# A change to a kernel

A Trainium2 kernel in raw Bass. Each change is traced through the code before it is run; then its result is given, and at the end why.

## The inputs

From the reference program:

~~~python
kernel_name = 'mk_recurrent_d2_jaxref_r8_2af2d1'
~~~

The reference program's inputs, by name, type and shape:

~~~text
L0_attn_x: float32 [8, 512, 128]
L0_attn_Wq: float32 [128, 128]
L0_attn_bq: float32 [128]
L0_attn_Wk: float32 [128, 128]
L0_attn_bk: float32 [128]
L0_attn_Wv: float32 [128, 128]
L0_attn_bv: float32 [128]
L0_attn_Wp: float32 [128, 128]
L0_attn_bp: float32 [128]
L0_ffn_gate_w: float32 [128, 8]
L0_ffn_w_gate: float32 [8, 128, 256]
L0_ffn_w_up: float32 [8, 128, 256]
L0_ffn_w_down: float32 [8, 256, 128]
L0_ffn_ws_gate: float32 [128, 256]
L0_ffn_ws_up: float32 [128, 256]
L0_ffn_ws_down: float32 [256, 128]
L1_attn_Wq: float32 [256, 128]
L1_attn_Wk: float32 [256, 128]
L1_attn_Wv: float32 [128, 128]
L1_attn_Wo: float32 [128, 128]
L1_ffn_cn_w1: float32 [128, 128]
L1_ffn_cn_b1: float32 [128]
L1_ffn_cn_w2: float32 [128, 64]
L1_ffn_cn_b2: float32 [64]
L1_ffn_cn_w3: float32 [64, 32]
L1_ffn_cn_b3: float32 [32]
L1_ffn_cn_w4: float32 [32, 1]
L1_ffn_cn_b4: float32 [1]
L1_ffn_gc_w1: float32 [128, 64]
L1_ffn_gc_b1: float32 [64]
L1_ffn_gc_w2: float32 [64, 32]
L1_ffn_gc_b2: float32 [32]
L1_ffn_gc_w3: float32 [32, 1]
L1_ffn_gc_b3: float32 [1]
L1_ffn_adaptive_range: float32 [1]
~~~

## The kernel

This version passes the check below. Parts that the changes do not touch are left out, as marked.

~~~python
from contextlib import ExitStack
import numpy as np
import concourse.bass as bass
from concourse import mybir
F32 = mybir.dt.float32
BF16 = mybir.dt.bfloat16
F32R = mybir.dt.float32r
U32 = mybir.dt.uint32
ALU = mybir.AluOpType
ACT = mybir.ActivationFunctionType
AX_X = mybir.AxisListType.X
P = 128
C = 128
B, T = 8, 512
TT = T // P
NT = B * TT
H, DH = 16, 8
DQ1 = 16
GH = 4
NG = H // GH
STRIP = P // GH
NCOMP = C + H
STEPS = NG * TT
PAIRS = ((0, 0), (0, 1), (1, 0), (1, 1), (0, 2), (2, 0))
KROWS = 96
HALVES = ((0, 0), (0, 1), (1, 0))
HROWS = DH * len(HALVES)
EPS_LN = 1e-5
EXPERTS, DFF = 8, 256
CHUNKS = DFF // P
EPS_L1 = 1e-12
def wait(engine, semaphore, count):
    if isinstance(count, int) and count <= 0:
        return
    engine.wait_ge(semaphore, count)
def shape_constants():
    ident = np.eye(P, dtype=np.float32)
    tri = np.triu(np.ones((P, P), np.float32))
    ones = np.ones((P, P), np.float32)
    sel = np.zeros((P, NG, NCOMP), np.float32)
    for g in range(NG):
        for j in range(GH):
            for d in range(DH):
                sel[STRIP * j + d, g, (GH * g + j) * DH + d] = 1.0
            sel[STRIP * j + DH, g, C + GH * g + j] = 1.0
    pairs = np.zeros((P, 2, NCOMP), np.float32)
    for j in range(GH):
        for c in range(NG):
            h, at = GH * j + c, STRIP * j + (DH + 1) * (c % 2)
            for d in range(DH):
                pairs[at + d, c // 2, h * DH + d] = 1.0
            pairs[at + DH, c // 2, C + h] = 1.0
# ... lines 53 to 61 left out
    return np.concatenate([ident, tri, ones, sel.reshape(P, -1), twist, lower, pairs.reshape(P, -1)], axis=1)
CONST_COLS = 3 * P + NG * NCOMP + P + EXPERTS * EXPERTS
def build_program(nc, io):
    with ExitStack() as whole:
        def keep(name, shape, dt=F32):
            return whole.enter_context(nc.sbuf_tensor(name, shape, dt))
        S = {}
        S["bank"] = [whole.enter_context(nc.psum_tensor(f"bank{i}", [P, T], F32)) for i in range(2)]
        S["quad"] = whole.enter_context(nc.psum_tensor("quad", [P, 4, T], F32))
# ... lines 71 to 74 left out
        for name, n in (("ident", P), ("tri", P), ("ones", P), ("sel", NG * NCOMP), ("twist", P), ("lower", EXPERTS * EXPERTS)):
            S[name] = S["const"][:, o:o + n]
            o += n
        S["x"] = keep("x_tok", [P, NT, C])
        S["xnT"] = keep("xnT", [C, B * T])
        S["s"] = keep("s_tok", [P, NT, C])
        S["wT"] = keep("wT", [C, 4 * C])
        S["bqk"] = keep("bqk", [C, 2])
        S["bv"] = keep("bv", [C, 1])
        S["bp"] = keep("bp", [P, C])
        S["w1T"] = keep("w1T", [C, 6 * C])
        for name, a, b in (("wq1T", 0, 2), ("wk1T", 2, 4), ("wv1T", 4, 5), ("wo1T", 5, 6)):
            S[name] = S["w1T"][:, a * C:b * C]
        S["gate"] = keep("gate", [C, EXPERTS])
# ... lines 89 to 97 stand in the diff
        coupling(nc, io, S)
        attention1(nc, io, S)
def prepare_weights(nc, io, S):
    names = ("Wq", "Wk", "Wv", "Wp")
    with ExitStack() as ctx:
        def sb(name, shape, dt=F32):
            return ctx.enter_context(nc.sbuf_tensor(name, shape, dt))
        def sem(name):
            return ctx.enter_context(nc.semaphore(name))
# ... lines 107 to 111 left out
        scaled = sb("w_scaled", [P, 4, C])
# ... lines 113 to 115 left out
        small = sem("w_small_loaded")
        signed = sem("w_signed")
        summed = sem("w_summed")
        meaned = sem("w_meaned")
        differed = sem("w_differed")
        rebuilt = sem("w_rebuilt")
# ... lines 122 to 127 stand in the diff
            sp.dma_start(S["const"][:, :], io["shape_constants"][:, 0:CONST_COLS]).then_inc(loaded, 16)
            for n, name in enumerate(names):
                if n >= 2:
                    sp.dma_start(w[:, n, :], io["L0_attn_" + name]).then_inc(loaded, 32)
                    continue
                for f in range(GH):
                    rows = slice(STRIP * f, STRIP * (f + 1))
                    sp.dma_start(w[rows, n, :], io["L0_attn_" + name][rows, :].rearrange("(h d) c -> d h c", d=DH))\
                      .then_inc(loaded, 16)
                    sp.dma_start(S["bqk"][rows, n:n + 1],
                                 io["L0_attn_bq" if n == 0 else "L0_attn_bk"][rows].rearrange("(h d o) -> d h o", d=DH, o=1),
                                 allow_slow_non_contiguous=True)\
                      .then_inc(small, 16)
            sp.dma_start(S["gate"][:, :], io["L0_ffn_gate_w"]).then_inc(small, 16)
            sp.dma_start(S["bv"][:, :], io["L0_attn_bv"].rearrange("(c o) -> c o", o=1)).then_inc(small, 16)
            sp.dma_start(S["bp"][:, :], io["L0_attn_bp"].rearrange("(o c) -> o c", o=1).broadcast_to([P, C])).then_inc(small, 16)
            for n, name in enumerate(("Wq", "Wk")):
                for k in range(2):
                    src = io["L1_attn_" + name][k * P:(k + 1) * P, :].rearrange("(h d) c -> d h c", d=DQ1)
                    sp.dma_start(w1[:, 2 * n + k, :], src).then_inc(loaded1, 16)
            for n, name in enumerate(("Wv", "Wo")):
                sp.dma_start(w1[:, 4 + n, :], io["L1_attn_" + name]).then_inc(loaded1, 16)
# ... lines 150 to 160 stand in the diff
            act.activation(sign[:, :, :], w[:, :, :], ACT.Sign).then_inc(signed, 1)
            act.wait_ge(turned, 1)
            act.activation(S["w1T"][:, 0:T], S["quad"][:, 0, :], ACT.Copy)
            act.activation(S["w1T"][:, T:], S["quad"][:, 1, 0:2 * P], ACT.Copy)
            act.wait_ge(turned, 2)
            act.activation(S["wT"][:, :], S["misc"][:, :], ACT.Copy).then_inc(copied, 1)
        @block.vector
        def _(dve):
            dve.wait_ge(loaded, 16 * 13)
            dve.tensor_reduce(alpha[:, 0:4], w[:, :, :], AX_X, ALU.add, apply_absolute_value=True).then_inc(summed, 1)
            dve.wait_ge(signed, 1)
            dve.tensor_tensor(diff[:, :, :], sign[:, :, :], w[:, :, :], ALU.subtract).then_inc(differed, 1)
            dve.wait_ge(summed, 1)
            dve.tensor_scalar(alpha[:, 4:8], alpha[:, 0:4], 1.0 / C, None, ALU.mult).then_inc(meaned, 1)
            dve.wait_ge(differed, 1)
            dve.tensor_tensor(binary[:, :, :], w[:, :, :], diff[:, :, :], ALU.add).then_inc(rebuilt, 1)
            dve.wait_ge(rebuilt, 1)
            dve.wait_ge(meaned, 1)
            dve.tensor_tensor(scaled[:, :, :], binary[:, :, :], alpha[:, 4:8, None].broadcast_to([P, 4, C]), ALU.mult).then_inc(multiplied, 1)
        @block.tensor
        def _(pe):
            pe.wait_ge(loaded, 16 * 13)
            pe.wait_ge(loaded1, 16 * 6)
            for n in range(6):
                last = pe.transpose(S["quad"][:, n // 4, (n % 4) * P:(n % 4 + 1) * P], w1[:, n, :], S["ident"])
            last.then_inc(turned, 1)
            pe.wait_ge(multiplied, 1)
            for n in range(4):
                last = pe.transpose(S["misc"][:, n * P:(n + 1) * P], scaled[:, n, :], S["ident"])
            last.then_inc(turned, 1)
def layer_norm(nc, io, S, tag, loaded):
    x, xnT = S["x"], S["xnT"]
    with ExitStack() as ctx:
        def sb(name, shape, dt=F32):
            return ctx.enter_context(nc.sbuf_tensor(f"{tag}_{name}", shape, dt))
        def sem(name):
            return ctx.enter_context(nc.semaphore(f"{tag}_{name}"))
        xc = sb("normalised", [P, NT, C])
        stats = sb("stats", [P, NT, 6])
        mean_var = sb("mean_var", [P, NT, 2])
        vare = sb("vare", [P, NT])
        std = sb("std", [P, NT])
        rstd = sb("rstd", [P, NT])
        measured = sem("measured")
        joined = sem("joined")
        shifted = sem("shifted")
        rooted = sem("rooted")
        inverted = sem("inverted")
        scaled = sem("scaled")
# ... lines 210 to 212 left out
        def tiles(c):
            return slice(TT * c, TT * (c + 1))
        @block.vector
        def _(dve):
            for c in range(B + 1):
                if c < B:
                    if loaded is not None:
                        dve.wait_ge(loaded[c], 16)
                    for t in range(TT * c, TT * (c + 1)):
                        last = dve.bn_stats(out=stats[:, t, :], in_=x[:, t, :])
                    last.then_inc(measured, 1)
                if c >= 1:
                    dve.wait_ge(rooted, c)
                    dve.reciprocal(rstd[:, tiles(c - 1)], std[:, tiles(c - 1)]).then_inc(inverted, 1)
                if c < B:
                    dve.wait_ge(measured, c + 1)
                    for t in range(TT * c, TT * (c + 1)):
                        last = dve.bn_aggr(out=mean_var[:, t, :], in_=stats[:, t, :])
                    last.then_inc(joined, 1)
                    dve.wait_ge(joined, c + 1)
                    dve.tensor_scalar(vare[:, tiles(c)], mean_var[:, tiles(c), 1], EPS_LN, None, ALU.add).then_inc(shifted, 1)
                if c >= 1:
                    dve.wait_ge(inverted, c)
                    for t in range(TT * (c - 1), TT * c):
                        last = dve.tensor_scalar(xc[:, t, :], x[:, t, :], mean_var[:, t, 0:1], rstd[:, t:t + 1],
                                                 ALU.subtract, ALU.mult)
                    last.then_inc(scaled, 1)
        @block.scalar
        def _(act):
            def store(c):
                act.wait_ge(turned, c + 1)
                act.activation(xnT[:, T * c:T * (c + 1)], S["bank"][c % 2][:, :], ACT.Copy).then_inc(stored, 1)
            for c in range(B):
                act.wait_ge(shifted, c + 1)
                act.activation(std[:, tiles(c)], vare[:, tiles(c)], ACT.Sqrt).then_inc(rooted, 1)
                if c >= 2:
                    store(c - 2)
            store(B - 2)
            store(B - 1)
        @block.tensor
        def _(pe):
            for c in range(B):
                pe.wait_ge(scaled, c + 1)
                if c >= 2:
                    pe.wait_ge(stored, c - 1)
                for t in range(TT):
                    last = pe.transpose(S["bank"][c % 2][:, t * P:(t + 1) * P], xc[:, TT * c + t, :], S["ident"])
                last.then_inc(turned, 1)
def attention0(nc, io, S):
    scale = DH ** -0.5
    with ExitStack() as ctx:
        def sb(name, shape, dt=F32):
            return ctx.enter_context(nc.sbuf_tensor("a0_" + name, shape, dt))
        def sem(name):
            return ctx.enter_context(nc.semaphore("a0_" + name))
        full = [sb(f"full{i}", [P, T]) for i in range(2)]
        parts = [sb(f"parts{i}", [P, 2, T], F32R) for i in range(2)]
        qs, ks = ([S[name][i // 2][:, 8 * (i % 2):8 * (i % 2) + 8, :].rearrange("p h t -> p (h t)").bitcast(F32)
                   .rearrange("p (c t) -> p c t", c=NG) for i in range(4)] for name in ("qs", "ks"))
        va = [sb(f"va{i}", [P, TT, H, STRIP]) for i in range(2)]
        probs = sb("probs", [P, 8, T])
        osb = [sb(f"osb{i}", [P, 2, T]) for i in range(2)]
        nmax = [sb(f"nmax{i}", [P, P]) for i in range(2)]
        nparts = sb("nparts", [DQ1, 2, P], F32R)
        rden = sb("rden", [P, 2, 2, H])
        yn = sb("yn", [P, TT, C])
        yT = sb("yT", [C, T])
        E = EXPERTS
# ... lines 281 to 290 stand in the diff
        n_high = sem("n_high")
        av_mm, o_read = sem("av_mm"), sem("o_read")
        gate_mm, bias_mm, bias_done = sem("gate_mm"), sem("bias_mm"), sem("bias_done")
        zeroed, filled = sem("zeroed"), sem("filled")
        rec = sem("rec")
        route_step, r_exponents = sem("route_step"), sem("route_exponents")
        sel, sel_in = sb("sel", [P, 2 * NCOMP]), sem("sel_in")
        av = S["av"]
        wT = S["wT"]
        score_banks = (S["bank"][0], S["bank"][1], S["misc"])
        block = ctx.enter_context(nc.Block())
# ... lines 302 to 309 stand in the diff
            return m // TT, m % TT
        units = []
        for s in range(-AHEAD, LAST):
            if s + AHEAD < LAST:
                units.append(("max", s + AHEAD, 0))
            if (s + AHEAD) % TT == 0 and TT <= s + AHEAD <= LAST:
# ... lines 316 to 323 left out
        row_no = {u: n for n, u in enumerate(units)}
        cols = [("qk", 0, 0), ("qk", 0, 1), ("v", 0, 0), ("qk", 1, 0), ("qk", 1, 1)]
        for s in range(LAST):
            b, t = s // 16, s % 16
            cols += [("s", s, j) for j in range(GH)]
            if t == 4 and b >= 1:
                cols.append(("y", b - 1, 0))
            if t in (5, 6) and b + 2 < B:
                cols.append(("qk", b + 2, t - 5))
            if t == 9 and b + 1 < B:
                cols.append(("v", b + 1, 0))
        cols.append(("y", B - 1, 0))
        col_no = {u: n for n, u in enumerate(cols)}
        def row_slot(n):
# ... lines 338 to 359 stand in the diff
                for i in range(2):
                    for j in range(GH):
# ... lines 362 to 388 stand in the diff
        @block.tensor
        def _(pe):
            def q_k(b, op):
                n = col_no["qk", b, op]
                wait(pe, col_free, n - 2)
                pe.matmul(col_bank(n)[:, :], wT[:, op * C:(op + 1) * C], S["xnT"][:, T * b:T * (b + 1)], start=True, stop=True)\
                  .then_inc(col_mm, 1)
            def values(b):
                n = col_no["v", b, 0]
                wait(pe, col_free, n - 2)
                for t in range(TT):
                    last = pe.matmul(col_bank(n)[:, C * t:C * (t + 1)], S["xnT"][:, T * b + t * P:T * b + (t + 1) * P],
                                     wT[:, 2 * C:3 * C], start=True, stop=True)
                last.then_inc(col_mm, 1)
            def gates():
                for t in range(NT):
                    last = pe.matmul(av[:, EXPERTS * t:EXPERTS * (t + 1)], S["xnT"][:, t * P:(t + 1) * P], S["gate"][:, :],
                                     start=True, stop=True)
                last.then_inc(gate_mm, 1)
            def output_bias():
                pe.matmul(S["quad"][:, 2, 0:C], S["bv"][:, 0:1].broadcast_to([C, P]), wT[:, 3 * C:4 * C],
                          start=True, stop=True).then_inc(bias_mm, 1)
            def maxima(m, i):
                n = row_no["max", m, i]
# ... lines 413 to 419 stand in the diff
                    at = slice(STRIP * r, STRIP * r + HROWS)
                    last = pe.matmul(row_slot(n)[:, k, :], qs[b % 4][at, c, qt * P:(qt + 1) * P].bitcast(F32R),
                                     ks[b % 4][at, c, :].bitcast(F32R), start=True, stop=True)
                last.then_inc(row_mm, 1)
            def turn(quad):
                n = row_no["turn", quad, 0]
                wait(pe, row_free, max(n - 1, row_no["max", TT * quad + TT - 1, 1] + 1))
                pe.transpose(row_slot(n)[:, 0, 0:P], nmax[quad % 2][:, :], S["ident"]).then_inc(row_mm, 1)
            def score(s, j):
                n = col_no["s", s, j]
                quad, kt = s // TT, s % TT
                b, c = quad // NG, quad % NG
                if kt == 0 and j == 0:
                    wait(pe, rows_in[quad % 2], ROWS * (quad // 2 + 1))
                wait(pe, col_free, n - 2)
                at = slice(STRIP * j, STRIP * j + HROWS + 2)
                pe.matmul(col_bank(n)[:, :], ks[b % 4][at, c, kt * P:(kt + 1) * P].bitcast(F32R),
                          qs[b % 4][at, c, :].bitcast(F32R), start=True, stop=True).then_inc(col_mm, 1)
            def weigh(s):
                b, c, kt = s // 16, s % 16 // TT, s % TT
                wait(pe, col_free, col_no["s", s, GH - 1] + 1)
                if kt == 0 and c % 2 == 0:
                    wait(pe, o_read, 2 * b + c // 2)
                for j in range(GH):
                    last = pe.matmul(av[STRIP * j:STRIP * (j + 1), :], va[b % 2][:, kt, GH * j + c, :],
                                     probs[:, (GH * s + j) % 8, :], start=(kt == 0 and c % 2 == 0),
# ... lines 446 to 459 left out
            def turn_y(b):
                n = col_no["y", b, 0]
                wait(pe, col_free, n - 2)
                wait(pe, row_free, row_no["gather", b, 1] + 1)
                for t in range(TT):
                    last = pe.transpose(col_bank(n)[:, t * P:(t + 1) * P], yn[:, t, :], S["ident"])
                last.then_inc(col_mm, 1)
            def project(b):
                n = row_no["proj", b, 0]
                wait(pe, row_free, n - 1)
                wait(pe, col_free, col_no["y", b, 0] + 1)
                for t in range(TT):
# ... lines 472 to 480 stand in the diff
            gates()
            pe.wait_ge(bias_done, 1)
            for s in range(-AHEAD, 0):
                maxima(s + AHEAD, 0)
                if s + AHEAD == TT:
                    turn(0)
# ... lines 487 to 518 left out
        def _(act):
            def read_qk(b, op):
                n = col_no["qk", b, op]
                wait(act, col_mm, n + 1)
                if b >= 1:
                    wait(act, (split_q, split_k)[op], b)
                act.activation(full[op][:, :], col_bank(n)[:, :], ACT.Identity, bias=S["bqk"][:, op:op + 1]).then_inc(col_free, 1)
            def read_v(b):
                n = col_no["v", b, 0]
                wait(act, col_mm, n + 1)
                if b >= 2:
                    wait(act, av_mm, 16 * (b - 1))
                got = col_bank(n).rearrange("p (t h d) -> p t h d", t=TT, d=DH)
                act.activation(va[b % 2][:, :, 0::2, 0:DH], got[:, :, 0::2, :], ACT.Copy)
                act.activation(va[b % 2][:, :, 1::2, DH + 1:2 * DH + 1], got[:, :, 1::2, :], ACT.Copy).then_inc(col_free, 1)
            def exps(s):
                for j in range(GH):
                    n = col_no["s", s, j]
                    if j == 0:
                        wait(act, av_mm, s - 1)
                    wait(act, col_mm, n + 1)
                    act.activation(probs[:, (GH * s + j) % 8, :], col_bank(n)[:, :], ACT.Exp, scale=scale).then_inc(col_free, 1)
            def read_o(b, half):
                wait(act, av_mm, 16 * b + 8 * half + 8)
                if b >= 2 and half == 0:
                    wait(act, row_mm, row_no["gather", b - 2, 1] + 1)
                act.activation(osb[b % 2][:, half, :], av[:, :], ACT.Copy).then_inc(o_read, 1)
            def read_y(b):
                n = col_no["y", b, 0]
                wait(act, col_mm, n + 1)
# ... lines 549 to 561 stand in the diff
            act.activation(expo[:, :, :], shifted[:, :, :], ACT.Exp).then_inc(r_exponents, 1)
            for s in range(LAST):
                b, t = s // 16, s % 16
                exps(s)
                if t == 0 and b >= 1:
                    read_o(b - 1, 1)
# ... lines 568 to 570 left out
                    read_y(b - 1)
                if t in (5, 6) and b + 2 < B:
                    read_qk(b + 2, t - 5)
                if t == 9 and b + 1 < B:
                    read_v(b + 1)
            read_o(B - 1, 1)
# ... lines 577 to 593 stand in the diff
                at = 2 * TT * (1 - i) + qt
                wait(dve, row_mm, n + 1)
                dve.tensor_reduce(nmax[quad % 2][:, at:at + 2 * TT:TT], row_slot(n)[:, :, :], AX_X, ALU.max, negate=True)\
                   .then_inc(row_free, 1)
            def split_max(quad):
                n = row_no["turn", quad, 0]
# ... lines 600 to 603 left out
                dve.tensor_copy(nparts[:, 0, :], m).then_inc(n_high, 1)
                wait(dve, n_high, quad + 2)
                dve.tensor_tensor(nparts[:, 1, :], m, nparts[:, 0, :], ALU.subtract).then_inc(row_free, 1)
            def divide(b, u):
# ... lines 608 to 610 left out
                dve.reciprocal(rden[:, u, :, :], m[:, :, C:NCOMP]).then_inc(rec, 1)
                wait(dve, rec, 2 * b + u + 1)
                if u == 0 and b >= 1:
                    wait(dve, col_mm, col_no["y", b - 1, 0] + 1)
                dve.tensor_tensor(yn[:, 2 * u:2 * u + 2, :].rearrange("p k (h d) -> p k h d", d=DH),
                                  m[:, :, 0:C].rearrange("p k (h d) -> p k h d", d=DH),
                                  rden[:, u, :, :, None].broadcast_to([P, 2, H, DH]), ALU.mult).then_inc(row_free, 1)
            def read_s(b):
                n = row_no["proj", b, 0]
                wait(dve, row_mm, n + 1)
                dve.tensor_tensor(S["s"][:, TT * b:TT * (b + 1), :], row_slot(n)[:, 0, :].rearrange("p (t c) -> p t c", t=TT),
                                  S["bp"][:, None, :].broadcast_to([P, TT, C]), ALU.add).then_inc(row_free, 1)
            def over(a):
                return a[:, :, None].broadcast_to([P, NT, E])
            def route_scores():
                dve.wait_ge(gate_mm, 1)
                dve.tensor_copy(logits[:, :, :], av[:, 0:NT * E].rearrange("p (t e) -> p t e", e=E)).then_inc(route_step, 1)
# ... lines 628 to 630 left out
                dve.tensor_tensor(shifted[:, :, :], logits[:, :, :], over(top), ALU.subtract).then_inc(route_step, 1)
            def route_weights():
                dve.wait_ge(r_exponents, 1)
                dve.tensor_reduce(total[:, :], expo[:, :, :], AX_X, ALU.add).then_inc(route_step, 1)
                dve.wait_ge(route_step, 4)
                dve.reciprocal(inv[:, :], total[:, :]).then_inc(route_step, 1)
                dve.wait_ge(route_step, 5)
                dve.tensor_tensor(prob[:, :, :], expo[:, :, :], over(inv), ALU.mult).then_inc(route_step, 1)
                dve.wait_ge(route_step, 6)
                other = prob[:, :, None, :].broadcast_to([P, NT, E, E])
                own = prob[:, :, :, None].broadcast_to([P, NT, E, E])
                dve.tensor_tensor(above[:, :, :, :], other, own, ALU.is_gt)
                dve.tensor_tensor(level[:, :, :, :], other, own, ALU.is_ge).then_inc(route_step, 1)
                dve.wait_ge(route_step, 7)
                lower = S["lower"].rearrange("p (o e j) -> p o e j", o=1, e=E).broadcast_to([P, NT, E, E])
                dve.tensor_tensor(level[:, :, :, :], level[:, :, :, :], lower, ALU.mult).then_inc(route_step, 1)
                dve.wait_ge(route_step, 8)
                dve.tensor_tensor(level[:, :, :, :], level[:, :, :, :], above[:, :, :, :], ALU.max).then_inc(route_step, 1)
                dve.wait_ge(route_step, 9)
                dve.tensor_reduce(rank[:, :, :], level[:, :, :, :], AX_X, ALU.add).then_inc(route_step, 1)
                dve.wait_ge(route_step, 10)
                dve.scalar_tensor_tensor(out=chosen[:, :, :], in0=rank[:, :, :], scalar=1.5, in1=prob[:, :, :],
                                         op0=ALU.is_lt, op1=ALU.mult).then_inc(route_step, 1)
                dve.wait_ge(route_step, 11)
                dve.tensor_reduce(norm[:, :], chosen[:, :, :], AX_X, ALU.add).then_inc(route_step, 1)
                dve.wait_ge(route_step, 12)
                dve.tensor_scalar(floor[:, :], norm[:, :], 1e-20, None, ALU.add).then_inc(route_step, 1)
                dve.wait_ge(route_step, 13)
                dve.reciprocal(inv[:, :], floor[:, :]).then_inc(route_step, 1)
                dve.wait_ge(route_step, 14)
                dve.tensor_tensor(S["route"][:, :, :], chosen[:, :, :], over(inv), ALU.mult).then_inc(route_step, 1)
            dve.wait_ge(bias_mm, 1)
            dve.tensor_tensor(S["bp"][:, :], S["quad"][:, 2, 0:C], S["bp"][:, :], ALU.add).then_inc(bias_done, 1)
# ... lines 664 to 686 left out
def moe(nc, io, S):
    E = EXPERTS
    UNITS = CHUNKS * (E + 1)
    with ExitStack() as ctx:
        def sb(name, shape, dt=F32):
            return ctx.enter_context(nc.sbuf_tensor("m_" + name, shape, dt))
        def sem(name):
            return ctx.enter_context(nc.semaphore("m_" + name))
        wg = sb("wg", [C, E + 1, DFF])
        wu = sb("wu", [C, E + 1, DFF])
        wd = sb("wd", [P, E + 1, CHUNKS, C])
# ... lines 698 to 700 left out
        wt = [sb(f"wt{i}", [P, TT, E]) for i in range(2)]
# ... lines 702 to 721 left out
        def _(sp):
            def known(value):
                return value if isinstance(value, int) else sp.snap(sp.to_reg(value))
            def load(b, par):
# ... lines 726 to 731 left out
                sp.dma_start(xs[par][:, :], S["xnT"][:, bass.ds(col, T)]).then_inc(inputs_in, 16)
# ... lines 733 to 735 left out
            def store(b, par):
                tile0, before, done = known(b * TT), known(16 * b), known(b + 1)
                wait(sp, x_out, before)
                wait(sp, x_done, done)
                sp.dma_start(S["x"][:, bass.ds(tile0, TT), :], xo[par][:, :, :]).then_inc(x_out, 16)
            sp.dma_start(wg[:, 0, :], io["L0_ffn_ws_gate"]).then_inc(weights_in[0], 16)
            load(0, 0)
            sp.dma_start(wu[:, 0, :], io["L0_ffn_ws_up"]).then_inc(weights_in[0], 16)
            sp.dma_start(wd[:, 0, :, :], io["L0_ffn_ws_down"].rearrange("(k p) o -> p k o", p=P)).then_inc(weights_in[0], 16)
            for (a, z), arrived in zip(GROUPS[1:], weights_in[1:]):
                e = slice(a - 1, z - 1)
                sp.dma_start(wg[:, a:z, :], io["L0_ffn_w_gate"][e].rearrange("e c d -> c e d")).then_inc(arrived, 16)
                sp.dma_start(wu[:, a:z, :], io["L0_ffn_w_up"][e].rearrange("e c d -> c e d")).then_inc(arrived, 16)
# ... lines 749 to 760 left out
        def _(pe):
# ... lines 762 to 768 left out
            def down(b, par, u):
                e, k = u // CHUNKS, u % CHUNKS
                wait(pe, h_done, UNITS * b + u + 1)
                if k == 0:
                    wait(pe, acc_done, (E + 1) * b + e - 1)
# ... lines 774 to 796 left out
        def _(act):
            def finish(b, par):
                wait(act, acc_done, (E + 1) * (b + 1))
# ... lines 800 to 815 left out
        def _(dve):
            def accumulate(b, par, e):
# ... lines 818 to 822 left out
                else:
                    wait(dve, acc_done, (E + 1) * b + e)
                    dve.tensor_tensor(weighed[:, :, :], out, wt[par][:, :, e - 1:e].broadcast_to([P, TT, C]),
                                      ALU.mult).then_inc(weighed_done, 1)
                    wait(dve, weighed_done, E * b + e)
                    dve.tensor_tensor(acc[par][:, :, :], acc[par][:, :, :], weighed[:, :, :], ALU.add).then_inc(acc_done, 1)
            def finish(b, par):
                wait(dve, out_silu, b + 1)
                dve.tensor_tensor(prod[:, :, :], gated[:, :, :], st[par][:, :, :], ALU.mult).then_inc(prod_done, 1)
                wait(dve, prod_done, b + 1)
                wait(dve, x_out, 16 * (b - 1))
                dve.tensor_tensor(xo[par][:, :, :], prod[:, :, :], xt[par][:, :, :], ALU.add).then_inc(x_done, 1)
            def sequence(b, par, first=False):
                wait(dve, inputs_in, 64 * (b + 1))
                for u in range(UNITS):
# ... lines 838 to 840 left out
                    dve.tensor_tensor(hid[u % 2][:, :], act_g[u % 2][:, :], up_bank[:, u % 2, :], ALU.mult).then_inc(h_done, 1)
# ... lines 842 to 854 left out
def coupling(nc, io, S):
    CYCLES = 3
    D2, D3 = C // 2, C // 4
    with ExitStack() as ctx:
        def sb(name, shape, dt=F32):
            return ctx.enter_context(nc.sbuf_tensor("c_" + name, shape, dt))
        def sem(name):
            return ctx.enter_context(nc.semaphore("c_" + name))
# ... lines 863 to 876 left out
        loaded, copied, zeroed = sem("loaded"), sem("copied"), sem("zeroed")
# ... lines 878 to 884 left out
        bank, quad, misc = S["bank"], S["quad"], S["misc"]
# ... lines 886 to 890 left out
        def _(sp):
            n = 0
            for dst, name, rows in ((w1, "cn_w1", C), (w2, "cn_w2", C), (w3, "cn_w3", D2), (w4, "cn_w4", D3),
                                    (v1, "gc_w1", C), (v2, "gc_w2", D2), (v3, "gc_w3", D3)):
                if rows < C:
                    sp.wait_ge(zeroed, 1)
                sp.dma_start(dst[0:rows, :], io["L1_ffn_" + name]).then_inc(loaded, 16)
            for k, name, rows in ((B1, "cn_b1", C), (B2, "cn_b2", D2), (B3, "cn_b3", D3), (G1, "gc_b1", D2), (G2, "gc_b2", D3)):
                sp.dma_start(bias[0:rows, k:k + 1], io["L1_ffn_" + name].rearrange("(c o) -> c o", o=1)).then_inc(loaded, 16)
# ... lines 900 to 904 left out
        def _(pool):
            for n, a in enumerate((w3, w4, v2, v3, bias, g1, g2)):
                last = pool.memset(a[:, :], 0.0)
            last.then_inc(zeroed, 1)
            pool.memset(h2[:, :], 0.0)
            pool.memset(h3[:, :], 0.0).then_inc(prepared, 1)
            for t in range(B):
                pool.tensor_copy(out[:, cols(t)], S["xnT"][:, cols(t)]).then_inc(copied, 1)
# ... lines 913 to 1002 left out
        def _(dve):
            for t in range(B):
                last = dve.tensor_reduce(means[:, t:t + 1], S["xnT"][:, cols(t)], AX_X, ALU.add)
            last.then_inc(g_vec, 1)
            dve.wait_ge(g_vec, 1)
            dve.tensor_scalar(context[:, :], means[:, :], 1.0 / T, None, ALU.mult).then_inc(g_vec, 1)
# ... lines 1009 to 1012 left out
            dve.tensor_scalar(half[:, 3:4], bias[:, AR:AR + 1], 0.7, None, ALU.mult).then_inc(g_vec, 1)
            dve.wait_ge(g_vec, 3)
            dve.wait_ge(g_act, 3)
            dve.tensor_scalar(base[:, :], gt[:, :], half[:, 3:4], 0.1, ALU.mult, ALU.add).then_inc(g_vec, 1)
            dve.wait_ge(g_vec, 4)
            def update(n, t):
                wait(dve, lay[3], n + 1)
                wait(dve, delta_done, n)
                dve.tensor_scalar(coup[:, :], tf[:, :], half[:, 2:3], base[:, t:t + 1], ALU.mult, ALU.add).then_inc(coupled, 1)
# ... lines 1022 to 1024 left out
                dve.tensor_tensor(delta[:, :], coup[:, :], quad[:, 3, :], ALU.mult).then_inc(delta_done, 1)
                wait(dve, delta_done, n + 1)
                dve.tensor_tensor(out[:, cols(t)], out[:, cols(t)], delta[:, :], ALU.add).then_inc(updated, 1)
# ... lines 1028 to 1036 left out
def attention1(nc, io, S):
    with ExitStack() as ctx:
        def sb(name, shape, dt=F32):
            return ctx.enter_context(nc.sbuf_tensor("a1_" + name, shape, dt))
        def sem(name):
            return ctx.enter_context(nc.semaphore("a1_" + name))
        xs = [sb(f"xs{i}", [C, T]) for i in range(2)]
        full = [sb(f"full{i}", [P, T]) for i in range(2)]
        rest = sb("rest", [P, T])
        parts = [sb(f"parts{i}", [P, 3, T], BF16) for i in range(4)]
        qs, ks = [q[0:KROWS] for q in S["qs"]], [k[0:KROWS] for k in S["ks"]]
        va = [sb(f"va{i}", [P, TT, H, STRIP]) for i in range(2)]
# ... lines 1049 to 1058 left out
        zeroed, filled = sem("zeroed"), sem("filled")
# ... lines 1060 to 1069 left out
        quad, av, misc = S["quad"], S["av"], S["bank"][0]
        misc2 = S["bank"][1]
        block = ctx.enter_context(nc.Block())
        STACK = 16 * 2 * len(PAIRS)
        @block.sync
        def _(sp):
            def known(value):
                return value if isinstance(value, int) else sp.snap(sp.to_reg(value))
            def load_xs(b, par):
                col, mine, used, projected = known(b * T), known(16 * b), known(b - 1), known(4 * (b - 1))
                wait(sp, xs_in, mine)
                wait(sp, qk_mm, projected)
                wait(sp, v_mm, used)
                sp.dma_start(xs[par][:, :], S["xnT"][:, bass.ds(col, T)]).then_inc(xs_in, 16)
# ... lines 1084 to 1089 left out
            def stack(b, par, half):
                done = stack_b if half else stack_a
                split_now, scores_now, before = known(4 * b + 2 + 2 * half), known(64 * (b - 2) + 32 * (half + 1)), known(STACK * b)
                wait(sp, done, before)
                wait(sp, split, split_now)
                wait(sp, s_mm, scores_now)
                heads = slice(8 * half, 8 * half + 8)
                for n, (i, j) in enumerate(PAIRS):
                    for op, (dst, part) in enumerate(((qs, i), (ks, j))):
                        sp.dma_start(dst[par][DQ1 * n:DQ1 * (n + 1), heads, :], parts[2 * half + op][:, part, :]).then_inc(done, 16)
            def store(b):
                row, summed, before = known(b), known(b + 1), known(16 * b)
                wait(sp, so_out, before)
                wait(sp, so_done, summed)
                sp.dma_start(io["out"].rearrange("b (t p) c -> p b t c", p=P)[:, bass.ds(row, 1), :, :],
                             so[:, :, :]).then_inc(so_out, 16)
# ... lines 1106 to 1135 left out
        def _(pool):
            def split_one(c, k):
                f, r, pt = full[k % 2], rest, parts[k]
                wait(pool, qk_cast, c + 1)
                wait(pool, split, c)
                pool.tensor_tensor(r[:, :], f[:, :], pt[:, 0, :], ALU.subtract).then_inc(rested, 1)
                pool.tensor_tensor(pt[:, 1, :], f[:, :], pt[:, 0, :], ALU.subtract).then_inc(second, 1)
                wait(pool, rested, c + 1)
                wait(pool, second, c + 1)
                pool.tensor_tensor(pt[:, 2, :], r[:, :], pt[:, 1, :], ALU.subtract).then_inc(split, 1)
# ... lines 1146 to 1153 left out
        def _(pe):
# ... lines 1155 to 1166 left out
            def score(b, par, t, j):
                g, kt = t // TT, t % TT
                h, n = GH * g + j, 4 * t + j
                if t == 0 and j == 0:
                    wait(pe, stack_a, STACK * (b + 1))
                if t == 8 and j == 0:
                    wait(pe, stack_b, STACK * (b + 1))
# ... lines 1174 to 1251 left out
        def _(act):
            def read_qk(b, k):
# ... lines 1254 to 1256 left out
                act.activation(full[op][:, :], misc2[:, :], ACT.Copy).then_inc(qk_read, 1)
# ... lines 1258 to 1266 left out
            def read_o(b, par, g):
                wait(act, av_mm, 16 * b + 4 * g + 4)
                wait(act, c_mm, 2 * (b - 1))
                act.activation(osb[par][:, g, :], av[:, :], ACT.Copy).then_inc(o_read, 1)
            def read_yT(b):
                wait(act, yt_mm, b + 1)
                wait(act, pr_mm, b)
                act.activation(yT[:, :], misc[:, :], ACT.Copy).then_inc(yt_read, 1)
# ... lines 1275 to 1298 left out
        def _(dve):
            for i in range(2):
                dve.memset(va[i][:, :, :, :].bitcast(U32), 0).then_inc(zeroed, 1)
            for i in range(2):
                dve.memset(vext[i][:, :, C:NCOMP], 1.0)
            dve.wait_ge(zeroed, 2)
            for i in range(2):
                dve.memset(va[i][:, :, :, DH:DH + 1], 1.0).then_inc(filled, 1)
            dve.wait_ge(filled, 2)
            def cast(b, k):
                half, op = k // 2, k % 2
                wait(dve, qk_read, 4 * b + k + 1)
                wait(dve, stack_b if half else stack_a, STACK * b)
                dve.tensor_copy(parts[k][:, 0, :], full[op][:, :]).then_inc(qk_cast, 1)
            def mask(b, t):
# ... lines 1314 to 1316 left out
                dve.tensor_tensor(blocks, blocks, S["tri"][:, None, :].broadcast_to([P, GH, P]), ALU.mult).then_inc(masked, 1)
            def read_v(b, par):
                wait(dve, v_mm, b + 1)
                wait(dve, av_mm, 16 * (b - 1))
                wait(dve, c_mm, 2 * (b - 1))
                dve.tensor_copy(va[par][:, :, :, 0:DH], misc[:, :].rearrange("p (t h d) -> p t h d", t=TT, d=DH)).then_inc(v_read, 1)
                dve.tensor_copy(vext[par][:, :, 0:C], misc[:, :].rearrange("p (t c) -> p t c", t=TT)).then_inc(v_read, 1)
            def divide(b, pair):
# ... lines 1325 to 1327 left out
                dve.tensor_scalar(den[:, :, :], m[:, :, C:NCOMP], 2 * EPS_L1, None, ALU.add).then_inc(floored, 1)
                wait(dve, floored, c)
                dve.reciprocal(rden[:, :, :], den[:, :, :]).then_inc(rec, 1)
# ... lines 1331 to 1333 left out
                dve.tensor_tensor(yn[:, 2 * pair:2 * pair + 2, :].rearrange("p k (h d) -> p k h d", d=DH),
                                  m[:, :, 0:C].rearrange("p k (h d) -> p k h d", d=DH),
                                  rden[:, :, :, None].broadcast_to([P, 2, H, DH]), ALU.mult).then_inc(yn_done, 1)
            def result(b):
                wait(dve, pr_mm, b + 1)
                wait(dve, xg_in, 32 * (b + 1))
                dve.tensor_tensor(prod[:, :, :], misc[:, :].rearrange("p (t c) -> p t c", t=TT), xg[:, 1], ALU.mult).then_inc(prod_done, 1)
                wait(dve, prod_done, b + 1)
                wait(dve, so_out, 16 * b)
                dve.tensor_tensor(so[:, :, :], prod[:, :, :], xg[:, 0], ALU.add).then_inc(so_done, 1)
# ... lines 1344 to 1374 left out
def kernel(**inputs):
# ... lines 1376 to 1380 left out
    io = {}
    for name, a in arrays.items():
        io[name[3:]] = nc.dram_tensor(name, a.shape, mybir.dt.from_np(a.dtype), kind="ExternalInput").ap()
    io["out"] = nc.dram_tensor("out_0", (B, T, C), F32, kind="ExternalOutput").ap()
# ... lines 1385 to 1387 left out
~~~

## The check

Each version is built for the chip and then run in the instruction-level simulator with its race detector on. The run must end, and the outputs must be finite and agree with the reference within bounds. A version can fail by a data race, a semaphore race, a deadlock, NaN or inf, wrong values, a read of memory that it has not written, or a refusal by the build. The simulator fills memory that was never written with NaN and refuses most reads of bytes that still belong to an earlier tile.

## Change 1, to the kernel above

~~~diff
--- before.py
+++ after.py
@@ -89,9 +89,9 @@
         S["route"] = keep("route", [P, NT, EXPERTS])
         S["qs"] = [keep(f"q_stack{i}", [P, H, T], BF16) for i in range(2)]
         S["ks"] = [keep(f"k_stack{i}", [P, H, T], BF16) for i in range(2)]
+        S["spread"] = [nc.dram_tensor(f"spread{i}", (2, GH, NG, STRIP, T), F32).ap() for i in range(2)]
         S["x_loaded"] = [whole.enter_context(nc.semaphore(f"x_loaded{c}")) for c in range(B)]
         prepare_weights(nc, io, S)
-        layer_norm(nc, io, S, "ln0", S["x_loaded"])
         attention0(nc, io, S)
         moe(nc, io, S)
         layer_norm(nc, io, S, "ln1", None)
@@ -122,6 +122,7 @@
         multiplied = sem("w_multiplied")
         turned = sem("w_turned")
         copied = sem("w_copied")
+        cleared = sem("w_stacks_cleared")
         block = ctx.enter_context(nc.Block())
         @block.sync
         def _(sp):
@@ -150,11 +151,15 @@
             xv = io["L0_attn_x"].rearrange("b (t p) c -> b p t c", p=P)
             for c in range(B):
                 sp.dma_start(S["x"][:, TT * c:TT * (c + 1), :], xv[c]).then_inc(S["x_loaded"][c], 16)
-            sp.wait_ge(small, 16 * 11)
+            sp.wait_ge(cleared, 2)
+            for spread in S["spread"]:
+                for op in range(2):
+                    sp.dma_start(spread[op, :, NG - 1], S["ks"][0][:, 0:2, :].rearrange("p h t -> p (h t)").bitcast(F32)).then_inc(small, 16)
+            sp.wait_ge(small, 16 * 15)
         @block.gpsimd
         def _(pool):
             for tensor in S["ks"]:
-                pool.memset(tensor[:, :, :].bitcast(F32), 1.0)
+                pool.memset(tensor[:, :, :].bitcast(F32), 1.0).then_inc(cleared, 1)
         @block.scalar
         def _(act):
             act.wait_ge(loaded, 16 * 13)
@@ -281,10 +286,18 @@
         logits = sb("logits", [P, NT, E])
         shifted, expo, prob, rank, chosen = (sb(n, [P, NT, E]) for n in ("shifted", "expo", "prob", "rank", "chosen"))
         top, total, inv, norm, floor = (sb(n, [P, NT]) for n in ("top", "total", "inv", "norm", "floor"))
-        above, level = (sb(n, [P, NT, E, E]) for n in ("above", "level"))
-        projected, evened = sem("projected"), sem("evened")
+        x, xnT = S["x"], S["xnT"]
+        xc = sb("normalised", [P, NT, C])
+        above, level = (xc[:, NT // 2 * i:NT // 2 * (i + 1), :].rearrange("p t c -> p (t c)")
+                        .rearrange("p (t e j) -> p t e j", e=E, j=E) for i in range(2))
+        stats = sb("stats", [P, NT, 6])
+        mean_var = sb("mean_var", [P, NT, 2])
+        vare, std, rstd = sb("vare", [P, NT]), sb("std", [P, NT]), sb("rstd", [P, NT])
+        measured, joined, varied, rooted = sem("measured"), sem("joined"), sem("varied"), sem("rooted")
+        inverted, scaled, ln_turned, ln_stored = sem("inverted"), sem("scaled"), sem("ln_turned"), sem("ln_stored")
+        written = sem("written")
         high, split_q, split_k = sem("high"), sem("split_q"), sem("split_k")
-        stacked = sem("stacked")
+        stacked = [sem("stacked0"), sem("stacked1")]
         rows_in = [sem("rows_in0"), sem("rows_in1")]
         row_mm, row_free = sem("row_mm"), sem("row_free")
         col_mm, col_free = sem("col_mm"), sem("col_free")
@@ -302,8 +315,8 @@
         QUADS = B * NG
         LAST = QUADS * TT
         AHEAD = 8
-        PIECES = GH * len(HALVES)
-        STACK = 16 * 2 * PIECES
+        STACK = 16 * 2
+        WRITES = 16 * 2 * len(HALVES)
         ROWS = 16 * 2 * GH
         def bank_of_max(s):
             m = s + AHEAD
@@ -338,22 +351,23 @@
             return S["quad"][:, 2 * (n % 2):2 * (n % 2) + 2, :]
         def col_bank(n):
             return score_banks[n % 3]
-        def stack(queue, b, op, r):
-            dst = (qs, ks)[op][b % 4]
-            for n, pair in enumerate(HALVES):
-                at = STRIP * r + DH * n
-                queue.dma_start(dst[at:at + DH, :, :], parts[op][STRIP * r:STRIP * (r + 1), pair[op], :].bitcast(F32))\
-                     .then_inc(stacked, 16)
+        def tiles(c):
+            return slice(TT * c, TT * (c + 1))
         @block.sync
         def _(sp):
-            def pieces(b, r):
-                if r == 0:
-                    wait(sp, split_q, b + 1)
-                    wait(sp, split_k, b + 1)
-                    if b >= 4:
-                        wait(sp, col_mm, col_no["s", 16 * (b - 4) + 15, GH - 1] + 1)
-                stack(sp, b, 0, r)
-                stack(sp, b, 1, r)
+            def spread(b, op):
+                wait(sp, (split_q, split_k)[op], b + 1)
+                if op == 0:
+                    wait(sp, stacked[b % 2], STACK * (b // 2))
+                for n, pair in enumerate(HALVES):
+                    sp.dma_start(S["spread"][b % 2][op, :, n], parts[op][:, pair[op], :].bitcast(F32)).then_inc(written, 16)
+            def stack(b):
+                wait(sp, written, WRITES * (b + 1))
+                if b >= 4:
+                    wait(sp, col_mm, col_no["s", 16 * (b - 4) + 15, GH - 1] + 1)
+                for op, dst in enumerate((qs, ks)):
+                    src = S["spread"][b % 2][op].rearrange("r n (d c) t -> (r n d) (c t)", d=DH)
+                    sp.dma_start(dst[b % 4].rearrange("p c t -> p (c t)"), src).then_inc(stacked[b % 2], 16)
             def max_rows(quad):
                 b, c = quad // NG, quad % NG
                 wait(sp, row_free, row_no["turn", quad, 0] + 1)
@@ -362,27 +376,36 @@
                         row = STRIP * j + HROWS + i
                         sp.dma_start(qs[b % 4][row:row + 1, c, :], nparts[TT * j:TT * (j + 1), i, :].bitcast(F32))\
                           .then_inc(rows_in[quad % 2], 16)
-            wait(sp, split_q, 1)
-            for r in (2, 3, 0, 1):
-                stack(sp, 0, 0, r)
+            spread(0, 0)
+            spread(0, 1)
+            stack(0)
             sp.dma_start(sel[:, :], io["shape_constants"][:, CONST_COLS:]).then_inc(sel_in, 16)
             for b in range(-1, B):
                 for c in range(NG):
                     if 0 <= NG * b + 2 + c < QUADS:
                         max_rows(NG * b + 2 + c)
-                    if b + 2 < B:
-                        pieces(b + 2, c)
+                    if c in (0, 1) and b + 2 < B:
+                        spread(b + 2, c)
+                    if c == 1 and b + 2 < B:
+                        stack(b + 2)
         @block.gpsimd
         def _(pool):
             def split_one(b, op, done):
                 f, pt = full[op], parts[op]
                 wait(pool, col_free, col_no["qk", b, op] + 1)
                 if b >= 1:
-                    wait(pool, stacked, STACK * b)
+                    wait(pool, written, WRITES * b)
                 pool.tensor_copy(pt[:, 0, :], f[:, :]).then_inc(high, 1)
                 wait(pool, high, max(1, 2 * b + op))
                 pool.tensor_tensor(pt[:, 1, :], f[:, :], pt[:, 0, :], ALU.subtract).then_inc(done, 1)
-            split_one(0, 0, split_q)
+            for i in range(2):
+                pool.memset(va[i][:, :, :, :].bitcast(U32), 0).then_inc(zeroed, 1)
+                pool.memset(nmax[i][:, :], 0.0)
+                pool.wait_ge(zeroed, i + 1)
+                pool.memset(va[i][:, :, 0::2, DH:DH + 1], 1.0)
+                pool.memset(va[i][:, :, 1::2, 2 * DH + 1:2 * DH + 2], 1.0).then_inc(filled, 1)
+                if i == 0:
+                    split_one(0, 0, split_q)
             for b in range(1, B):
                 split_one(b, 0, split_q)
                 split_one(b, 1, split_k)
@@ -413,7 +436,7 @@
                 quad, qt = m // TT, m % TT
                 b, c = quad // NG, quad % NG
                 if m % 16 == 0 and i == 0:
-                    wait(pe, stacked, STACK * (b + 1))
+                    wait(pe, stacked[b % 2], STACK * (b // 2 + 1))
                 wait(pe, row_free, n - 1)
                 for k in range(2):
                     r = 2 * (1 - i) + k
@@ -472,9 +495,21 @@
                     last = pe.matmul(row_slot(n)[:, 0, t * P:(t + 1) * P], yT[:, t * P:(t + 1) * P], wT[:, 3 * C:4 * C],
                                      start=True, stop=True)
                 last.then_inc(row_mm, 1)
+            def turn_x(c):
+                pe.wait_ge(scaled, c + 1)
+                wait(pe, ln_stored, c - 1)
+                for t in range(TT):
+                    last = pe.transpose(S["quad"][:, c % 2, t * P:(t + 1) * P], xc[:, TT * c + t, :], S["ident"])
+                last.then_inc(ln_turned, 1)
+            turn_x(0)
+            turn_x(1)
+            pe.wait_ge(ln_stored, 1)
             q_k(0, 0)
             q_k(0, 1)
             values(0)
+            for c in range(2, B):
+                turn_x(c)
+            pe.wait_ge(ln_stored, B)
             q_k(1, 0)
             q_k(1, 1)
             output_bias()
@@ -549,13 +584,28 @@
                 if b >= 1:
                     wait(act, row_mm, row_no["proj", b - 1, 0] + 1)
                 act.activation(yT[:, :], col_bank(n)[:, :], ACT.Copy).then_inc(col_free, 1)
+            def root(c):
+                act.wait_ge(varied, c + 1)
+                act.activation(std[:, tiles(c)], vare[:, tiles(c)], ACT.Sqrt).then_inc(rooted, 1)
+            def store(c):
+                act.wait_ge(ln_turned, c + 1)
+                act.activation(xnT[:, T * c:T * (c + 1)], S["quad"][:, c % 2, :], ACT.Copy).then_inc(ln_stored, 1)
+            root(0)
+            root(1)
+            store(0)
             read_qk(0, 0)
             read_qk(0, 1)
-            act.wait_ge(split_k, 1)
-            for r in (2, 3, 0, 1):
-                stack(act, 0, 1, r)
+            root(2)
+            store(1)
+            root(3)
+            act.wait_ge(filled, 1)
+            read_v(0)
+            for c in range(4, B):
+                root(c)
+                store(c - 2)
+            store(B - 2)
+            store(B - 1)
             act.wait_ge(filled, 2)
-            read_v(0)
             read_qk(1, 0)
             read_qk(1, 1)
             act.wait_ge(route_step, 3)
@@ -577,17 +627,36 @@
             read_y(B - 1)
         @block.vector
         def _(dve):
-            for i in range(2):
-                dve.memset(va[i][:, :, :, :].bitcast(U32), 0).then_inc(zeroed, 1)
-                dve.memset(nmax[i][:, :], 0.0)
-            wait(dve, col_free, col_no["qk", 0, 1] + 1)
-            dve.tensor_copy(parts[1][:, 0, :], full[1][:, :]).then_inc(n_high, 1)
-            dve.wait_ge(n_high, 1)
-            dve.tensor_tensor(parts[1][:, 1, :], full[1][:, :], parts[1][:, 0, :], ALU.subtract).then_inc(split_k, 1)
-            dve.wait_ge(zeroed, 2)
-            for i in range(2):
-                dve.memset(va[i][:, :, 0::2, DH:DH + 1], 1.0)
-                dve.memset(va[i][:, :, 1::2, 2 * DH + 1:2 * DH + 2], 1.0).then_inc(filled, 1)
+            def normalise(c):
+                if c < B:
+                    dve.wait_ge(S["x_loaded"][c], 16)
+                    for t in range(TT * c, TT * (c + 1)):
+                        last = dve.bn_stats(out=stats[:, t, :], in_=x[:, t, :])
+                    last.then_inc(measured, 1)
+                if c >= 1:
+                    dve.wait_ge(rooted, c)
+                    dve.reciprocal(rstd[:, tiles(c - 1)], std[:, tiles(c - 1)]).then_inc(inverted, 1)
+                if c < B:
+                    dve.wait_ge(measured, c + 1)
+                    for t in range(TT * c, TT * (c + 1)):
+                        last = dve.bn_aggr(out=mean_var[:, t, :], in_=stats[:, t, :])
+                    last.then_inc(joined, 1)
+                    dve.wait_ge(joined, c + 1)
+                    dve.tensor_scalar(vare[:, tiles(c)], mean_var[:, tiles(c), 1], EPS_LN, None, ALU.add).then_inc(varied, 1)
+                if c >= 1:
+                    dve.wait_ge(inverted, c)
+                    for t in range(TT * (c - 1), TT * c):
+                        last = dve.tensor_scalar(xc[:, t, :], x[:, t, :], mean_var[:, t, 0:1], rstd[:, t:t + 1],
+                                                 ALU.subtract, ALU.mult)
+                    last.then_inc(scaled, 1)
+            for c in range(B + 1):
+                normalise(c)
+                if c == 3:
+                    wait(dve, col_free, col_no["qk", 0, 1] + 1)
+                    dve.tensor_copy(parts[1][:, 0, :], full[1][:, :]).then_inc(n_high, 1)
+                    dve.wait_ge(n_high, 1)
+                    dve.tensor_tensor(parts[1][:, 1, :], full[1][:, :], parts[1][:, 0, :], ALU.subtract).then_inc(split_k, 1)
+            dve.wait_ge(filled, 2)
             def maxima(m, i):
                 n = row_no["max", m, i]
                 quad, qt = m // TT, m % TT
~~~

### Trace

1. Hunks in order.
 - `build_program`: two DRAM buffers `spread0/1` of shape (2, 4, 4, 32, 512) F32; the ln0 `layer_norm` call goes.
 - `prepare_weights`: semaphore `cleared`; four seed DMAs into `spread[op, :, 3]`; `small` target 176 becomes 240.
 - `attention0` buffers: `xc`, `stats`, `mean_var`, `vare`, `std`, `rstd`; `above`/`level` become views of `xc`; nine new semaphores; `stacked` becomes a pair.
 - Constants: `STACK` 32, `WRITES` 96.
 - Sync: `spread`, `stack`, a new loop.
 - Pool: fills of `va` and `nmax`; a wait on `written`.
 - PE: the `stacked` wait; `turn_x` on quad banks 0 and 1.
 - Scalar: `root`, `store`, a new order; its stack DMAs go.
 - Vector: `normalise`, the key split after c == 3, fills removed.

2. Seeds. `small` counts 8 `bqk` loads plus gate, bv and bp: 11. Four seeds make 15, matching `16 * 15`. The source `S["ks"][0][:, 0:2, :]` is 1024 bf16, or 512 F32, on 128 partitions. The target `[op, :, 3]` is 4 x 32 x 512, the same element count. `sp.wait_ge(cleared, 2)` covers both memsets, so the seeds carry 1.0. Plane n = 3 is never written again, since `HALVES` has n = 0..2.

3. Layout. Is the DRAM round trip the old layout? `"r n (d c) t -> (r n d) (c t)"` has strides r 65536, n 16384, d 2048, c 512, all of which merge. Row 32r + 8n + d, column block c reads part row 32r + 4d + c. The old piece sent 32 rows to 8 rows by 4 blocks in that same order. Equal. Rows 24 to 31 become 1.0 in `ks` (as the memset gave) and also in `qs`, whose rows 24 and 25 `max_rows` must replace later.

4. Could `stack(b)` overwrite maxima rows? `max_rows` waits `row_free` for the turn of its quad. That turn follows PE maxima, which waited `stacked[b % 2]`, so both DMAs have landed. The other way round, `stack(4)` into slot 0 waits `col_mm` for score step 15's last product; PE had waited every `rows_in` of batch 0 before its scores. Both orders hold.

5. Counts with mixed increments. For b = 0, PE waits `stacked[0] >= 32`; for b = 2, 64. `stack(2)` issues only after `spread(2, 0)` has waited `stacked[0] >= 32`, so batch 2 cannot fill batch 0's count. That wait also protects `spread[0]` in DRAM from being overwritten while read. For b = 7 the target is 128 on `stacked[1]`, from batches 1, 3, 5, 7. `written`: six DMAs are 96; `stack(b)` waits 96(b+1) before any `spread(b+1)` issues, so counts do not mix. The Trainium skill's DMA page warns that two DMAs sharing a semaphore can meet a partial count early; here each wait asks for the full total issued so far. Pool's `written >= 96*b` guards rewriting `parts`.

6. Sync queue cycle? At b = -1: `spread(1,0)`, `spread(1,1)`, `stack(1)`, then `max_rows(0)` and `max_rows(1)`. Batch 1's Q/K need only the prologue. At b = 0: `max_rows(2)`, `spread(2,0)`, `max_rows(3)`, `spread(2,1)`, `stack(2)`, then `max_rows(4)` and `max_rows(5)`. Q/K of batch 2 are read at t = 5 and 6, needing quad 1's rows, already sent. Turn 2 comes near s = 4 and turn 3 near s = 8, and quad 3's rows are first used at s = 12. Batch 2 maxima start at s = 24. The last trips have b + 2 = 8 and skip the spreads. No cycle.

7. Normalisation prologue by hand. DVE `normalise(0)` gives varied 1; root(0); `normalise(1)` gives scaled 1 and varied 2; `turn_x(0)` and root(1); `normalise(2)` gives scaled 2; `turn_x(1)`; store(0) gives `ln_stored` 1; PE then runs `q_k(0,0)`, `q_k(0,1)`, `values(0)` on `xnT` columns 0..511, just stored. Does DVE block before root(2)? `normalise(3)` needs rooted 3; Scalar reaches root(2) after both Q/K reads, whose PE inputs are already available. The split then waits `col_free` 2, already given. root(3) needs varied 4, set within `normalise(3)`. `turn_x(3)` needs scaled 4, set in `normalise(4)` after the split, and `ln_stored` 2 from store(1). Middle trip c = 5: root(5), store(3) needs `ln_turned` 4: available. The last, `turn_x(7)`, needs scaled 8 from `normalise(8)` and `ln_stored` 6. Closed.

8. PSUM. `turn_x(c)` writes quad bank c % 2 after `ln_stored >= c - 1`, which is store(c-2), so no reader of that bank remains. `pe.wait_ge(ln_stored, B)` precedes `gates` and every row slot; the bias uses bank 2.

9. Pool fills. `memset` of SBUF is legal on Pool. Zeroing is waited with `zeroed >= i + 1` before the ones. The first one-fill and the `nmax` memset have no increment of their own; `filled` comes from a later Pool instruction, and the Trainium skill's GPSIMD queue is strict FIFO with completion needing all cores. Scalar waits `filled` 1 before `read_v(0)` and 2 before anything touches `va[1]`. DVE waits `filled` 2 before writing `nmax`. Pool's `split_one(0, 0)` between the fills waits `col_free` 1, which needs no fill.

10. `xc` alias. Each half is 16 x 128 = 2048 = 32 x 8 x 8 elements. Could `above` be written while PE still transposes `xc`? Writes follow `r_exponents`, issued by Scalar after store(7) waited `ln_turned` 8. Ordered.

11. Key split: `n_high` still rises once before maxima quads, so `quad + 2` stands. `high` reaches 1, 2, 3 as the waits expect. `read_qk(1, op)` waits its own split at 1.

12. Space, bytes per partition. Kept: const 4608 (its line is unseen, but `CONST_COLS` = 1152), x/xnT/s 49152, wT 2048, bqk+bv+bp 524, w1T 3072, gate 32, route 1024, stacks 65536: 125996. Attention: full 4096, parts 8192, va 16384, probs 16384, osb 8192, nmax and nparts 2048, rden 256, yn and yT 4096, six routing tiles 6144, five small 640, xc 16384, statistics 1408, sel 1152: 85376. The total is 211372, about 211424 with small tiles padded, under about 208 KiB. It fits by about 1.5 KiB, because `above` and `level` now live in `xc`.

13. Removed names `projected` and `evened` appear in no printed line; any use in left-out lines cannot be seen. `x_loaded` is now waited by DVE in `normalise`.

14. Weighing: no fault was found. The riskiest access is the full 128-row `stack` DMA over `qs` rows 24 and 25, closed by the `stacked` wait before maxima and the `row_free` wait in `max_rows`. The narrow space margin is the second risk. The forecast is a pass.

Verdict before the run: it passes the check (chance of passing: 87 in 100).

### Result

The version passed the check. It also gave the right result on a Trainium2 chip.

## Why change 1 passed

A near version failed with a semaphore race:

~~~text
SemaphoreRace: SP (I-175) increments semaphore 132:a0_stacked from 32 to 48 and is not ordered after PE (I-722)'s wait for it >= 32, which can be met by SP (I-163) (incremented it to 16), SP (I-164) (incremented it to 32) and also by SP (I-164) (incremented it to 32) and this update: on hardware the wait may pass after either.
~~~

From that version to this one:

~~~diff
--- before.py
+++ after.py
@@ -298,5 +298,5 @@
         written = sem("written")
         high, split_q, split_k = sem("high"), sem("split_q"), sem("split_k")
-        stacked = sem("stacked")
+        stacked = [sem("stacked0"), sem("stacked1")]
         rows_in = [sem("rows_in0"), sem("rows_in1")]
         row_mm, row_free = sem("row_mm"), sem("row_free")
@@ -359,5 +359,5 @@
                 wait(sp, (split_q, split_k)[op], b + 1)
                 if op == 0:
-                    wait(sp, stacked, STACK * (b - 1))
+                    wait(sp, stacked[b % 2], STACK * (b // 2))
                 for n, pair in enumerate(HALVES):
                     sp.dma_start(S["spread"][b % 2][op, :, n], parts[op][:, pair[op], :].bitcast(F32)).then_inc(written, 16)
@@ -368,5 +368,5 @@
                 for op, dst in enumerate((qs, ks)):
                     src = S["spread"][b % 2][op].rearrange("r n (d c) t -> (r n d) (c t)", d=DH)
-                    sp.dma_start(dst[b % 4].rearrange("p c t -> p (c t)"), src).then_inc(stacked, 16)
+                    sp.dma_start(dst[b % 4].rearrange("p c t -> p (c t)"), src).then_inc(stacked[b % 2], 16)
             def max_rows(quad):
                 b, c = quad // NG, quad % NG
@@ -437,5 +437,5 @@
                 b, c = quad // NG, quad % NG
                 if m % 16 == 0 and i == 0:
-                    wait(pe, stacked, STACK * (b + 1))
+                    wait(pe, stacked[b % 2], STACK * (b // 2 + 1))
                 wait(pe, row_free, n - 1)
                 for k in range(2):
~~~

The weak point is completion counting on the stack loads. In the old kernel Pool waited `wait(pool, stacked, STACK * b)` before splitting batch b, so no batch b piece could be issued until batch b-1's had landed. The change makes Pool wait on `written`, which removes that order.

In the near version `stack(0)` takes the one semaphore to 32. `spread(1, 0)` waits `STACK * (1 - 1)` = 0, which is no wait, so `stack(1)` can add while batch 0 is still landing. PE's `wait(pe, stacked, STACK * (b + 1))` for 32 may then be met without both batch 0 loads. The message says so: I-163 and I-164, or I-164 and I-175. Likely I-163 and I-164 are `stack(0)`'s two DMAs and I-175 is `stack(1)`'s first.

In the passing version batch 1 counts on `stacked[1]`. The next user of `stacked[0]` is `stack(2)`, and `spread(2, 0)` first waits `stacked[b % 2]` for `STACK * (2 // 2)` = 32. Only batch 0's two loads can supply that, so no later increment can stand in. The rule is the message's; the Trainium skill's DMA page gives the same hazard and advises one semaphore per in-flight slot.

The trace in hindsight. The forecast was right. Step 5 decided it: separate counts for batches 0 and 1, and `spread(2, 0)` waiting 32 before `stack(2)`.
Step 5 is false in "each wait asks for the full total issued so far": Pool's `split_one(1, 1)` waits `written` for 96 while `spread(1, 0)` may already have issued three more DMAs, towards 144. It is safe because `stack(0)` waited 96 first.
Step 6 is false in "The last trips have b + 2 = 8": b = 6 gives 8, b = 7 gives 9.
Step 12's total recounts to 211372, but lines 71 to 74 are left out and the padding is a guess; the result settles that it fits. It also settles step 13's doubt about removed names in unseen lines. Step 13 is false in saying that `projected` appears in no printed line: `load_xs` in `attention1` assigns and waits on a local variable of that name, which does not depend on the removed semaphore. No second fault was named.

To carry over. When a change replaces a wait that also kept successive DMA batches apart on one semaphore, check that no later batch can add to that semaphore before the earlier batch's full count has been waited for, by the issuing queue or by an engine whose later signal that queue waits for, or give batches in flight together separate semaphores.
